# A change to a kernel

A Trainium2 kernel in raw Bass. Each change is traced through the code before it is run; then its result is given, and at the end why.

## The inputs

From the reference program:

~~~python
kernel_name = 'mk_flamingo_gated_d1_seqx_r4_f1fa02'
~~~

The reference program's inputs, by name, type and shape:

~~~text
x: float32 [4, 512, 512]
ctx_2048: float32 [4, 512, 512]
g_xattn: float32 [1]
g_ffn: float32 [1]
L0_xattn_ln_w: float32 [512]
L0_xattn_ln_b: float32 [512]
L0_xattn_wq: float32 [2048, 512]
L0_xattn_wq_scale: float32 []
L0_xattn_q_in_scale: float32 [512]
L0_xattn_wqx: float32 [2048, 512]
L0_xattn_wqx_scale: float32 []
L0_xattn_qx_in_scale: float32 [512]
L0_xattn_wk: float32 [1024, 512]
L0_xattn_wk_scale: float32 []
L0_xattn_k_in_scale: float32 [512]
L0_xattn_wv: float32 [1024, 512]
L0_xattn_wv_scale: float32 []
L0_xattn_v_in_scale: float32 [512]
L0_xattn_w_kv_x: float32 [2048, 512]
L0_xattn_qln_w: float32 [128]
L0_xattn_qln_b: float32 [128]
L0_xattn_kln_w: float32 [128]
L0_xattn_kln_b: float32 [128]
L0_xattn_qxln_w: float32 [128]
L0_xattn_qxln_b: float32 [128]
L0_xattn_kxln_w: float32 [128]
L0_xattn_kxln_b: float32 [128]
L0_xattn_wproj: float32 [512, 4096]
L0_xattn_proj_w_scale: float32 []
L0_xattn_proj_in_scale: float32 []
L0_xattn_proj_smooth: float32 [4096]
L0_ffn_w_gate_up: float32 [4096, 512]
L0_ffn_w_down: float32 [512, 2048]
~~~

## The kernel

This version passes the check below. Parts that the changes do not touch are left out, as marked.

~~~python
from contextlib import ExitStack
import concourse.bass as bass
from concourse import mybir
ALU = mybir.AluOpType
ACT = mybir.ActivationFunctionType
AX = mybir.AxisListType.X
F32 = mybir.dt.float32
F16 = mybir.dt.float16
BF16 = mybir.dt.bfloat16
U16 = mybir.dt.uint16
RMAX = bass.bass_isa.ReduceOp.max
EPS = 1e-5
MAGIC = 12582912.0
NB, S, DM, D, NG = 4, 512, 512, 128, 8
NT = NB * 4
NIT = NB * NG
SLOTS = 16
NSLOT = NIT * SLOTS
# ... lines 19 to 24 left out
FIRST, PAST = -28, NSLOT + 20
PVLAG = 9
PVS = ((0,), (1,), (2, 3), ())
GEMM_AT = 7
TILES = ((0, 0), (0, 1), (1, 0), (1, 1), (2, 0), (2, 1), (3, 0), (3, 1))
# ... lines 30 to 39 stand in the diff
SCALE_AT = {"sum": 303, "whole": 308, "fac": 310}
FLAG_AT = {"sum": 306, "whole": 324, "fac": 326}
# ... lines 42 to 60 left out
def tiles_at(n, step=0):
    it, j = divmod(n - GEMM_AT + 2 * SLOTS, SLOTS)
    return [(it, *TILES[j // 2])] if j % 2 == step and 0 <= it < NIT else []
def heads_at(n):
    out = []
    for o in range(6):
        it, j = divmod(n - HEADS_AT[o] + SLOTS, SLOTS)
        if j == 0 and 0 <= it < NIT:
# ... lines 69 to 75 stand in the diff
        it, j = divmod(n - after - TILE_LOAD[t] + 2 * SLOTS, SLOTS)
        if j == 0 and 0 < it < NG:
            out.append((it, t))
    return out
def prep_at(n, what):
    return [(it, t) for it, t in tiles_of(n, PREP[what]) if t < 4]
# ... lines 82 to 84 left out
    it, j = divmod(n - KV_AT[what] + 2 * SLOTS, SLOTS)
    return [it] if j == 0 and 0 < it < NG else []
def x_steps(n, what):
    b, at = divmod(n, NG * SLOTS)
# ... lines 89 to 91 left out
def out_at(n):
    hc, t = divmod(n - PVLAG, 4)
    return [hc] if 0 <= hc < NHC and t == 2 else []
def pairs_at(n, when):
    pair, j = divmod(n - when, 8)
    return [pair] if j == 0 and 0 <= pair < NHC // 2 else []
def stored(pairs, i):
    return 16 * ((pairs - i + 2) // 3)
SUMS = [("sum", "wgu", j, j) for j in range(32)] + [("sum", "wd", j, 32 + j) for j in range(16)]
SPLITS = [("split", "wp", j, j) for j in range(32)]
JOBS = [t for i in range(16) for t in SUMS[3 * i:3 * i + 3] + SPLITS[2 * i:2 * i + 2]]
# ... lines 103 to 105 left out
LAST_SPLIT = max(m for m, job in enumerate(JOBS) if job[0] == "split")
LAST_SUM = max(m for m, job in enumerate(JOBS) if job[0] == "sum")
def job_slots():
    scale = JOBS.index(("scale", None, 0, 0))
    at = {JOBS_FROM + m * 8 // 3: m for m in range(scale)}
# ... lines 111 to 114 left out
def job_tables():
    value, before = {}, {}
# ... lines 117 to 123 left out
    for m, (what, _, _, _) in enumerate(JOBS):
        i = (K0 + m) % 2
        before[m] = (store.get(i), summed.get(i))
# ... lines 127 to 135 left out
        elif what == "split":
            for name in ("l_hi", "l_lo", f"l_st{i}", "l_ab"):
                up(name, m)
# ... lines 139 to 144 stand in the diff
        now = [("AB"[half], it * 4 + tt) for it, tt, half in tiles_at(n)]
        now += [("T", it * 6 + o) for it, o in heads_at(n)]
        now += [("X", 4 * b + kt) for b, kt in x_steps(n, "turn")]
        now += [("W", it) for it in kv_at(n, "whole")] + [("C", b) for b, _ in x_steps(n, "cxw")]
        now += [("S", 0)] * (n == SCALE_AT["whole"]) + [("F", 0)] * (n == FLAG_AT["whole"])
        order += [(n, use) for use in now]
    bank, older = {}, {}
    last = {k: ("X0", 0) for k in range(4)}
    turn = [5, 6, 7, 0, 1, 2, 3]
    for n, use in order:
# ... lines 155 to 158 left out
        bank[use] = k
        if k in last:
            older[use] = last[k]
        last[k] = use
    return bank, older, [last[k] for k in range(4)]
BANK, OLDER, RAMP_LAST = ring_tables()
# ... lines 165 to 172 left out
    def wait_ge(self, sem, value):
        if value > self.passed.get(sem, 0):
            self.passed[sem] = value
            self.e.wait_ge(self.sems[sem], value)
    def done(self, instruction):
        self.links += 1
        instruction.then_inc(self.sems[self.name], 1)
        self.e.wait_ge(self.sems[self.name], self.links)
SEMS = (
    "const x_ld ctx_ld w_ld0 w_ld1 raw_ld0 raw_ld1 raw_ld2 w_st0 w_st1 cat_st0 cat_st1 cat_st2 l_st0 l_st1 "
# ... lines 183 to 190 stand in the diff
).split()
def flamingo(nc, x, ctx, w4, wkv, lnp, insc, hln, smooth, scal, wp, wgu, wd, ident, out):
    ws = nc.dram_tensor("ws", (NG, 128, 8192), F16, kind="Internal").ap()
    catd = nc.dram_tensor("catd", (NB, 128, 32, S), F16, kind="Internal").ap()
    wpld = nc.dram_tensor("wpld", (128, 32, 512), F16, kind="Internal").ap()
    wgt = nc.dram_tensor("wgt", (128, 32, 512), BF16, kind="Internal").ap()
    wdt = nc.dram_tensor("wdt", (128, 16, 512), BF16, kind="Internal").ap()
    with ExitStack() as top:
        psum = top.enter_context(nc.psum_tensor("psum", [128, 8, 512], F32))
        def sbt(stack, name, shape, dt):
            return stack.enter_context(nc.sbuf_tensor(name, shape, dt))
# ... lines 202 to 206 left out
        ratio = c("ratio", [128, 4, 6])
# ... lines 208 to 214 left out
        wmean, magic = c("wmean", [128, 3, 5]), c("magic", [128, 1])
# ... lines 216 to 223 left out
        raw = [c(f"raw{i}", [128, 768]) for i in range(3)]
# ... lines 225 to 232 left out
        xh = [a(f"xh{i}", [128, 4, 6, 128]) for i in range(2)]
        ast, bst = [a(f"ast{i}", [128, 2, 6]) for i in range(2)], [a(f"bst{i}", [128, 6]) for i in range(2)]
        ars, brs = [a(f"ars{i}", [128, 2, 4]) for i in range(2)], [a(f"brs{i}", [128, 2, 2]) for i in range(2)]
        y32 = [a(f"y32_{i}", [128, 512]) for i in range(2)]
        qk = [a(f"qk{i}", [128, 6, 2, 512], F16) for i in range(2)]
        first = qk[1][:, 0, 0, :].bitcast(F32)
# ... lines 239 to 248 left out
        cy = [a(f"cy{i}", [128, 1024], BF16) for i in range(3)]
# ... lines 250 to 267 left out
        wgs = xqt[:].rearrange("p a b c -> p (a b c)").rearrange("p (k n) -> p k n", k=4)
        cat = [wbt[:, i, :].rearrange("p (k n) -> p k n", k=32) for i in range(2)]
        xr2 = [raw[i][:, 0:512] for i in range(2)]
        late_src = {"wgu": wgu, "wd": wd, "wp": wp}
        SB = lambda n: psum[:, n % 4, :]
        OB = psum[:, 4, :]
        PJ = psum[:, 0, :]
        TR = psum[:, 1, :].bitcast(BF16)
        DN = psum[:, 2, :]
# ... lines 277 to 280 left out
        XBANK = lambda b, kt: psum[:, BANK["X", 4 * b + kt], :] if b > 0 else psum[:, kt, :]
        def out_place(hc):
            it, s = divmod(hc, 4)
            b, g = divmod(it, NG)
            return it, s, b, s // 2 * 16 + g * 2 + s % 2
        def pt_part(n):
# ... lines 287 to 294 stand in the diff
                                ("cat_st2", stored(NHC // 2, 2))):
                q.wait_ge(name, value)
        def weights_over(q):
            q.wait_ge("gb", NIT * 4)
            q.wait_ge("cx_lo", NB * 4)
            q.wait_ge("l_ab", JV["l_ab", LAST_SPLIT])
            for m in (len(JOBS) - 2, len(JOBS) - 1):
                q.wait_ge(f"l_st{(K0 + m) % 2}", JV[f"l_st{(K0 + m) % 2}", m])
        def sp_program(handle):
# ... lines 304 to 308 left out
            def load_ctx(b):
                q.wait_ge("x_tr", 4 * b + 4)
                e.dma_start(xt[:], ctx[b]).then_inc(s["ctx_ld"], 16)
            def load_raw(it, t):
                k = place_of(it, t)
                q.wait_ge("w_dn", k - 2)
                src = wkv[it][:, (t - 4) * 512:(t - 3) * 512] if t >= 4 else w4[it][:, t * 768:(t + 1) * 768]
                e.dma_start(raw[k % 3][:, 0:src.shape[1]], src).then_inc(s[f"raw_ld{k % 3}"], 16)
            def store_w(it, k):
                cols = slice(k * 1024, (k + 1) * 1024)
                q.wait_ge("w_dn", it * 6 + 6)
                e.dma_start(ws[it][:, cols], wbt[:, it % 2, cols]).then_inc(s[f"w_st{it % 2}"], 16)
            def load_w(it, k):
                cols = slice(k * 1024, (k + 1) * 1024)
# ... lines 323 to 344 left out
            def store_job(m):
                what, src, j, _ = JOBS[m]
                i = (K0 + m) % 2
                if what == "tern":
                    q.wait_ge("l_t2", JV["l_t2", m])
                    dst = wgt if src == "wgu" else wdt
                    e.dma_start(dst[:, j, :], raw[i][:, 512:768].bitcast(BF16)).then_inc(s[f"l_st{i}"], 16)
                elif what == "split":
                    q.wait_ge("l_lo", JV["l_lo", m])
                    e.dma_start(wpld[:, j], raw[i][:, 512:768].bitcast(F16)).then_inc(s[f"l_st{i}"], 16)
            def load_cat(u):
                b, h = divmod(u, 2)
                if u >= 2:
                    q.wait_ge("pj", 2 * (u - 2) + 2)
# ... lines 359 to 385 stand in the diff
                nw, j = divmod(n + 8 + 2 * SLOTS, SLOTS)
                if j < 8 and NG <= nw < NIT:
                    load_w(nw, j)
                for pair in pairs_at(n, OUT_AT["store"]):
                    _, _, b, ft = out_place(2 * pair)
                    q.wait_ge("o_q", 2 * pair + 2)
                    e.dma_start(catd[b][:, ft:ft + 2, :], cy[pair % 3][:].bitcast(F16).rearrange(
                        "p (f t) -> p f t", f=2)).then_inc(s[f"cat_st{pair % 3}"], 16)
                for it, t in tiles_of(n, 0):
# ... lines 395 to 401 stand in the diff
                for b, _ in x_steps(n, "ctx"):
                    load_ctx(b)
# ... lines 404 to 406 left out
                m = JOB_AT.get(n - 3, -1)
                if m >= 0:
# ... lines 409 to 426 stand in the diff
            for T in range(NT + 2):
                if 0 < T < NT and T % 2 == 1 and T // 2 + 2 < NT // 2:
                    load_cat(T // 2 + 2)
                if T + 2 < NT:
                    load_x2(T + 2)
# ... lines 432 to 437 left out
        def pe_program(handle):
            q = Queue(handle, "pe_own", s)
            e = q.e
            def read(kind, i):
                if kind == "A":
# ... lines 443 to 449 stand in the diff
                    q.wait_ge("xy", 16)
                elif kind == "X":
                    q.wait_ge("xy", 4 * i + 4)
                elif kind == "W":
                    q.wait_ge("wxf", i + 1)
                elif kind == "C":
                    q.wait_ge("cxf", i + 1)
# ... lines 457 to 459 left out
                if use in OLDER:
                    read(*OLDER[use])
# ... lines 462 to 474 stand in the diff
                free_bank(("S", 0))
                q.wait_ge("l_r", 1)
                e.matmul(psum[:, BANK["S", 0], 0:2], ones[:], wsc[:, 0:2], start=True, stop=True).then_inc(s["l_ar"], 1)
# ... lines 478 to 482 left out
            def x_turn(b, kt):
                bank = XBANK(b, kt)
# ... lines 485 to 487 left out
                for t in range(4):
                    q.wait_ge("x_n", 4 * b + t + 1)
                    ins = e.transpose(bank[:, t * 128:(t + 1) * 128], xt[:, t, kt * 128:(kt + 1) * 128], idf[:])
                ins.then_inc(s["x_tr"], 1)
            def gemm(it, tt, part):
                b, i, n = it // NG, it % 2, it * 4 + tt
                xv = xq[b % 2][:].bitcast(F16)
                if part == 0:
# ... lines 496 to 502 stand in the diff
                    free_bank(("B", n))
                if part < 3 and tt == 0:
                    q.wait_ge("x_q", xq_value(b, (0, 1, 3)[part]))
                if part == 3 and tt == 0:
                    q.wait_ge("cx_lo", 4 * b + 4)
                    if b == 0:
                        q.wait_ge("w_dn", it * 6 + 6)
                bank = psum[:, BANK["A" if part < 2 else "B", n], :]
                ts = slice(tt * 128, (tt + 1) * 128)
                if part < 3:
                    for v, o0, c0, c1 in ([(0, 0, 0, 256)], [(1, 256, 256, 512)],
                                          [(2, 0, 512, 640), (3, 128, 640, 768)])[part]:
                        for kt in range(4):
                            for h in range(2):
                                ins = e.matmul(bank[:, o0:o0 + c1 - c0], xv[:, v, kt * 512 + tt * 128:kt * 512 + (tt + 1) * 128],
                                               wb[i][:, h, kt, c0:c1], start=kt == 0 and h == 0, stop=kt == 3 and h == 1)
                        if v == 1:
                            ins.then_inc(s["ga"], 1)
                else:
                    for kt in range(4):
                        for k, (u, w) in enumerate(((0, 0), (0, 1), (1, 0))):
                            ins = e.matmul(bank[:, 256:512], ctxh[:, u, kt, ts], wkvb[i][:, w, kt, :],
                                           start=kt == 0 and k == 0, stop=kt == 3 and k == 2)
                    ins.then_inc(s["gb"], 1)
            def head(it, o):
# ... lines 528 to 534 stand in the diff
            def scores(n):
                it, sl_ = divmod(n, SLOTS)
                att, h, st = sl_ // 8, sl_ // 4 % 2, sl_ % 4
                i, jq, jk = it % 2, att * 2 + h, 4 + att
                q.wait_ge("hd_lo", it * 6 + max(HEAD_ORDER.index(jq), HEAD_ORDER.index(jk)) + 1)
                q.wait_ge("lo", n - 3)
# ... lines 541 to 543 left out
                for k, (u, w) in enumerate(((0, 0), (0, 1), (1, 0))):
                    ins = e.matmul(SB(n), qk[i][:, jq, u, ss], qk[i][:, jk, w, :], start=k == 0, stop=k == 2)
                ins.then_inc(s["scores"], 1)
            def pv(hc, t):
                it, att = hc // 4, hc % 4 // 2
                if t == 0:
                    for k in range(4):
                        q.wait_ge(f"tr{k}", 16 * (hc + 1))
                    q.wait_ge("vx_lo", it * 4 + 4)
                    q.wait_ge("o_y", hc)
                src, v = pt[hc % 2], vv[it % 3]
                for k, (u, w) in enumerate(((0, 0), (0, 1), (1, 0))):
                    ins = e.matmul(OB, v[:, t, u, att, :], src[:, w, t, :], start=t == 0 and k == 0, stop=t == 3 and k == 2)
                if t == 3:
                    ins.then_inc(s["pv"], 1)
            flag_value = []
            def project(T, k0, k1):
# ... lines 561 to 567 stand in the diff
                        q.wait_ge("flag", 1)
                        flag_value.append(e.value_load(flag[0:1, 0:1], min_val=0, max_val=1))
# ... lines 570 to 578 left out
            def turn_h1(T):
# ... lines 580 to 582 left out
                for kt in range(4):
                    ins = e.transpose(TR[:, kt * 128:(kt + 1) * 128], h1b[:, kt * 128:(kt + 1) * 128], idb[:])
                ins.then_inc(s["h1_tr"], 1)
            def gate_up(T, k):
# ... lines 587 to 593 stand in the diff
                        ins = e.matmul(dst, h1t[T % 2][:, kt, :], wgs[:, kt, c0:c0 + 512], start=kt == 0, stop=kt == 3)
                ins.then_inc(s["gu"], 1)
            def turn_h2(T, half_):
# ... lines 597 to 599 left out
                for k in range(8):
                    c0 = half_ * 1024 + k * 128
                    ins = e.transpose(TR2[:, k * 128:(k + 1) * 128], hq[:, c0:c0 + 128], idb[:])
                ins.then_inc(s["h2_tr"], 1)
            def down(T):
# ... lines 605 to 607 left out
                for k in range(16):
                    ins = e.matmul(DN, hqt[T % 2][:, k, :], wds[:, k, :], start=k == 0, stop=k == 15)
# ... lines 610 to 617 stand in the diff
                hc, t = divmod(n - PVLAG, 4)
                if 0 <= hc < NHC:
                    for u in PVS[t]:
                        pv(hc, u)
                for step in range(2):
                    for it, tt, half in tiles_at(n, step):
# ... lines 624 to 630 left out
                for b, _ in x_steps(n, "cxw"):
# ... lines 632 to 640 left out
            for T in range(NT + 2):
# ... lines 642 to 657 left out
                if T == 0:
                    q.wait_ge("o_y", NHC)
# ... lines 660 to 666 stand in the diff
                if 0 < T < NT:
                    turn_h1(T)
        def dve_program(handle):
            q = Queue(handle, "dve_own", s)
            e = q.e
            def factor(bank, whole, fac, kind, n):
# ... lines 673 to 687 left out
            def head_sums(it, t):
                k = place_of(it, t)
                r, h = raw[k % 3], 2 if t >= 4 else 5
                src = r[:, 0:512].rearrange("p (k n) -> p k n", k=2)[:, :, 0:128] if t >= 4 else \
                    r[:, 0:640].rearrange("p (k n) -> p k n", k=5)
                q.wait_ge(f"raw_ld{k % 3}", JV[f"raw_ld{k % 3}", k])
                q.wait_ge("wc", k - 2)
                return e.tensor_reduce(wmean[:, k % 3, 0:h], src, AX, ALU.add)
# ... lines 696 to 703 stand in the diff
                                       apply_absolute_value=True)
                if t == 5:
                    q.done(last)
                    e.tensor_tensor(wmx[:, it, 0:1], wmx[:, it, 2:3], wmx[:, it, 3:4], ALU.max).then_inc(s["wxp"], 1)
            def kv_factor(it):
                k = place_of(it, 4) % 3
                factor(WBANK(it), wmx[:, it, 1:2], wfa[:, it:it + 1], "wx", it)
                q.wait_ge("wxf", it + 1)
                q.wait_ge("wx_pt", 2 * it + 2)
                e.tensor_scalar(wmean[:, k:k + 2, 0:2], wmean[:, k:k + 2, 0:2], -1.0 / D, wfa[:, it:it + 1],
                                ALU.mult, ALU.mult).then_inc(s["wm"], 2)
# ... lines 715 to 730 left out
            def x_quant(b, k):
                part, step = divmod(k, 5)
# ... lines 733 to 754 left out
            def v_lo(it, tt):
                n, ix = it * 4 + tt, it % 3
                bank = psum[:, BANK["B", n], :]
                q.wait_ge("vh", n + 1)
                e.scalar_tensor_tensor(vv[ix][:, tt, 1], bank.rearrange("p (a b) -> p a b", a=2)[:, :, 128:256], VSCALE,
                                       vv[ix][:, tt, 0], ALU.mult, ALU.subtract).then_inc(s["vx_lo"], 1)
            def stats_a(it, tt):
# ... lines 762 to 764 left out
                bank = psum[:, BANK["A", n], :].rearrange("p (a h i) -> p a i h", a=2, h=2)
                e.bn_stats(ast[n % 2][:, 0, :], bank[:, 0])
                e.bn_stats(ast[n % 2][:, 1, :], bank[:, 1]).then_inc(s["a_st"], 1)
            def stats_b(it, tt):
# ... lines 769 to 771 left out
                bank = psum[:, BANK["B", n], :].rearrange("p (h i) -> p i h", h=2)
# ... lines 773 to 780 left out
            def norm_b(it, tt):
                n = it * 4 + tt
                q.wait_ge("vh", n + 1)
                q.wait_ge("b_rs", n + 1)
                q.wait_ge("hd_tr", (it - 1) * 6)
                e.tensor_tensor(xh[it % 2][:, tt, 4:6, :],
                                psum[:, BANK["B", n], :].rearrange("p (h i) -> p h i", h=2)[:, :, 0:128],
                                brs[n % 2][:, 1, :].unsqueeze(2).broadcast_to([128, 2, 128]),
                                ALU.mult).then_inc(s["b_n"], 1)
            def row_max(n):
                q.wait_ge("scores", n + 1)
                q.wait_ge("exp", n - 7)
                e.tensor_reduce(nmx[:, n % 8:n % 8 + 1], SB(n), AX, ALU.max, negate=True).then_inc(s["mx"], 1)
            def recip(n):
                k = slice(n % 8, n % 8 + 1)
                q.wait_ge("exp", n + 1)
                e.reciprocal(psm[:, k], psm[:, k]).then_inc(s["rc"], 1)
            def lo(n):
                k = n % 4
                q.wait_ge("hi", n + 1)
                e.scalar_tensor_tensor(pp[k][:, 1, :], SB(n), prs[:, n % 8:n % 8 + 1], pp[k][:, 0, :],
# ... lines 802 to 815 stand in the diff
                ins.then_inc(s["o_w"], 1)
            def job(m):
                what, src, j, _ = JOBS[m]
                i = (K0 + m) % 2
                f, o = raw[i][:, 0:512], raw[i][:, 512:768]
                if what in ("sum", "scale"):
                    return
                stored, summed = JB[m]
                if what == "tern":
                    ob = o.bitcast(BF16)[:, 0:512]
                    q.wait_ge("l_t1", JV["l_t1", m])
                    q.wait_ge(f"l_st{i}", JV[f"l_st{i}", stored])
# ... lines 828 to 843 left out
                    q.done(e.tensor_scalar(wsc[:, k:k + 1], psum[:, BANK["S", 0], k - 4:k - 3], 1.0 / size, EPS, ALU.mult, ALU.max))
# ... lines 845 to 918 left out
            for v in range(4):
                e.tensor_tensor(ysc[:, v, :], rins[:, v, :], lnp_s[:, 0:4], ALU.mult)
                ins = e.tensor_tensor(ybi[:, v, :], rins[:, v, :], lnp_s[:, 4:8], ALU.mult)
# ... lines 922 to 929 left out
            for h, v in enumerate(RATIO_OF):
                e.tensor_scalar(ratio[:, :, h], insc_s[:, v, :], cm[:, v:v + 1], (1.0, 1.0, 1.0, 8.0)[v], ALU.mult, ALU.mult)
# ... lines 932 to 934 left out
            q.wait_ge("pre_a", 1)
            e.tensor_tensor(cproj[:], cproj[:], tg[:, 0:1], ALU.mult)
# ... lines 937 to 949 stand in the diff
            q.wait_ge("pre_f", 1)
            q.done(e.tensor_scalar(hf[:], hf[:], float(D) ** -0.25, None, ALU.mult))
# ... lines 952 to 974 stand in the diff
                    if half == 0:
                        stats_a(it, tt)
                    else:
                        stats_b(it, tt)
            for n in range(FIRST, PAST):
                if 0 <= n - 1 < NSLOT:
                    recip(n - 1)
                if 0 <= n < NSLOT:
                    row_max(n)
                if 0 <= n - 2 < NSLOT:
# ... lines 985 to 991 stand in the diff
                    head_means(it, kt)
                for it, t in kv_prep_at(n, "part"):
                    kv_part(it, t)
                for it in kv_at(n, "fac"):
                    kv_factor(it)
# ... lines 997 to 1006 left out
                for b, _ in x_steps(n, "cxf"):
# ... lines 1008 to 1029 left out
        def act_program(handle):
            q = Queue(handle, "act_own", s)
            e = q.e
            def x_turned(b, kt, v):
                q.wait_ge("x_tr", 4 * b + kt + 1)
                q.wait_ge("const_ready", 1)
                if b >= 2 and kt == 0:
# ... lines 1037 to 1053 stand in the diff
                q.wait_ge("gb", (it - 1) * 4)
                q.wait_ge(f"w_st{i}", 128 * (it // 2))
                e.activation(wb[i][:, 0, kt, :], raw[k % 3][:], ACT.Copy).then_inc(s["w_hi"], 1)
            def kv_mid(it, t):
                k = place_of(it, t)
                q.wait_ge("wm", k + 1)
                r = raw[k % 3][:, 0:512].rearrange("p (k n) -> p k n", k=2)
                for kt in range(2):
                    e.activation(r[:, kt, 0:128], r[:, kt, 0:128], ACT.Identity, bias=wmean[:, k % 3, kt:kt + 1],
                                 scale=wfa[:, it:it + 1])
                e.activation(r[:, :, 128:256], r[:, :, 128:256], ACT.Copy, scale=wfa[:, it:it + 1]).then_inc(s["wc"], 1)
            def kv_hi(it, t):
                k, i = place_of(it, t), it % 2
                q.wait_ge("wc", k + 1)
                q.wait_ge("gb", (it - 1) * 4)
                q.wait_ge(f"w_st{i}", 128 * (it // 2))
                e.activation(wkvb[i][:, 0, 2 * t - 8:2 * t - 6], raw[k % 3][:, 0:512].rearrange("p (k n) -> p k n", k=2),
                             ACT.Copy).then_inc(s["w_hi"], 1)
            def ctx_mid(b, kt):
                q.wait_ge("cxf", b + 1)
                e.activation(xt[:, kt, :], xt[:, kt, :], ACT.Copy, scale=cfa[:, b:b + 1]).then_inc(s["cx_md"], 1)
            def ctx_hi(b, kt):
                q.wait_ge("cx_md", 4 * b + kt + 1)
                q.wait_ge("gb", b * NG * 4)
                e.activation(ctxh[:, 0, kt, :], xt[:, kt, :], ACT.Copy).then_inc(s["cx_hi"], 1)
            def v_hi(it, tt):
                n, ix = it * 4 + tt, it % 3
                bank = psum[:, BANK["B", n], :]
                q.wait_ge("b_st", n + 1)
# ... lines 1083 to 1088 stand in the diff
                q.wait_ge("hd_tr", n + 1)
                q.wait_ge("hd_lo", n - 1)
                e.activation(y32[n % 2][:], psum[:, BANK["T", n], :], ACT.Identity, bias=hb[:, vec:vec + 1],
                             scale=hw[:, vec:vec + 1]).then_inc(s["y32"], 1)
            def exps(n):
                k = slice(n % 8, n % 8 + 1)
                q.wait_ge("mx", n + 1)
                q.wait_ge("sc", n - 7)
                e.activation(SB(n), SB(n), ACT.Exp, bias=nmx[:, k], accum_out=psm[:, k]).then_inc(s["exp"], 1)
            def scale(n):
# ... lines 1099 to 1102 left out
            def hi(n):
# ... lines 1104 to 1106 left out
            def o_out(hc):
# ... lines 1108 to 1112 left out
                e.activation(cy[hc // 2 % 3][:, hc % 2 * 512:(hc % 2 + 1) * 512], OB, ACT.Copy,
                             scale=f).then_inc(s["o_y"], 1)
            def job(m):
# ... lines 1116 to 1118 left out
                if what == "sum":
                    q.wait_ge(f"raw_ld{i}", JV[f"raw_ld{i}", K0 + m])
                    e.activation(f, f, ACT.Abs, accum_out=wsum[:, col:col + 1]).then_inc(s["l_sum"], 1)
                elif what == "tern":
                    k = 6 if src == "wgu" else 7
                    q.wait_ge(f"raw_ld{i}", JV[f"raw_ld{i}", K0 + m])
                    q.wait_ge("l_sc", 1)
                    e.activation(f, f, ACT.Identity, bias=magic[:], scale=wsc[:, k:k + 1]).then_inc(s["l_t1"], 1)
                elif what == "split":
                    q.wait_ge("l_lo", JV["l_lo", m])
                    e.activation(f, o.bitcast(F16)[:, 0:512], ACT.Abs, accum_out=lsum[:, j:j + 1]).then_inc(s["l_ab"], 1)
# ... lines 1130 to 1156 stand in the diff
                    scale(n - 1)
                if 0 <= n < NSLOT:
                    exps(n)
                if 0 <= n - 1 < NSLOT:
                    hi(n - 1)
                for hc in out_at(n):
                    o_out(hc)
# ... lines 1164 to 1169 stand in the diff
                    x_turned(b, kt, 0)
                    x_turned(b, kt, 1)
# ... lines 1172 to 1181 stand in the diff
                    kv_mid(it, t)
                for it, t in kv_prep_at(n, "hi"):
                    kv_hi(it, t)
# ... lines 1185 to 1221 left out
        def pool_program(handle):
            q = Queue(handle, "pool_own", s)
            e = q.e
# ... lines 1225 to 1237 stand in the diff
                f = kfac[it % 4]
                q.wait_ge("cxf", b + 1)
                q.wait_ge("wxf", g + 1)
                q.wait_ge("o_y", (it - 3) * 4)
                e.tensor_scalar(f[:, 0:1], cmx[:, b, 1:2], wmx[:, g, 1:2], 2.0 ** -20, ALU.mult, ALU.mult)
                q.done(e.tensor_scalar(f[:, 1:2], cfa[:, b:b + 1], wfa[:, g:g + 1], 1.0, ALU.mult, ALU.mult))
                e.tensor_scalar(eps6[it % 4][:, 5:6], f[:, 1:2], f[:, 1:2], EPS * D, ALU.mult, ALU.mult)
                e.tensor_scalar(f[:, 2:4], aco[:, 16 + 2 * g:18 + 2 * g], f[:, 0:1], 8.0,
                                ALU.mult, ALU.mult).then_inc(s["gf"], 1)
# ... lines 1247 to 1249 left out
            def w_lo(it, kt):
                k, i = place_of(it, kt), it % 2
                q.wait_ge("w_hi", k + 1)
                e.tensor_tensor(wb[i][:, 1, kt, :], raw[k % 3][:], wb[i][:, 0, kt, :], ALU.subtract).then_inc(s["w_dn"], 1)
            def kv_lo(it, t):
                k, i, h = place_of(it, t), it % 2, slice(2 * t - 8, 2 * t - 6)
                q.wait_ge("w_hi", k + 1)
                e.tensor_tensor(wkvb[i][:, 1, h], raw[k % 3][:, 0:512].rearrange("p (k n) -> p k n", k=2),
                                wkvb[i][:, 0, h], ALU.subtract).then_inc(s["w_dn"], 1)
# ... lines 1259 to 1271 left out
            def rstd_a(it, tt):
                n = it * 4 + tt
                rs = ars[n % 2]
                q.wait_ge("a_st", n + 1)
                q.wait_ge("a_n", n - 1)
                q.wait_ge("gf", it + 1)
                q.done(e.tensor_tensor(rs[:, 0, :].rearrange("p (a h) -> p a h", h=2),
                                       ast[n % 2][:].rearrange("p a (h k) -> p a h k", k=3)[:, :, :, 2],
                                       eps6[it % 4][:, 0:4].rearrange("p (a h) -> p a h", h=2), ALU.add))
                e.tensor_tensor(rs[:, 1, :], rs[:, 0, :], mhalf[:, 0:4], ALU.pow).then_inc(s["a_rs"], 1)
            def rstd_b(it, tt):
# ... lines 1283 to 1289 stand in the diff
                e.tensor_tensor(rs[:, 1, :], rs[:, 0, :], mhalf[:, 0:2], ALU.pow).then_inc(s["b_rs"], 1)
            def head_hi(it, o):
                j, n = HEAD_ORDER[o], it * 6 + o
                q.wait_ge("y32", n + 1)
                q.wait_ge("scores", (it - 1) * SLOTS)
                e.tensor_scalar(qk[it % 2][:, j, 0, :], y32[n % 2][:], 1.0, 1.0, ALU.mult,
                                ALU.mult).then_inc(s["hd_hi"], 1)
            def head_lo(it, o):
                j, n = HEAD_ORDER[o], it * 6 + o
# ... lines 1299 to 1308 stand in the diff
                i = (K0 + m) % 2
                if what == "split":
                    q.wait_ge(f"raw_ld{i}", JV[f"raw_ld{i}", K0 + m])
                    e.tensor_scalar(wps[:, j, :], raw[i][:, 0:512], 1.0, 1.0, ALU.mult, ALU.mult).then_inc(s["l_hi"], 1)
            q.wait_ge("pre_v", 1)
            q.done(e.partition_all_reduce(rcm[:], cm[:], 128, RMAX))
            e.partition_all_reduce(hm[:], ha[:], 128, RMAX).then_inc(s["pre_p"], 1)
# ... lines 1316 to 1331 stand in the diff
                    if half == 0:
                        rstd_a(it, tt)
                    else:
                        rstd_b(it, tt)
# ... lines 1336 to 1341 stand in the diff
                for it in kv_at(n, "spread"):
                    w_spread(it)
                for it, kt in prep_at(n, "lo"):
                    w_lo(it, kt)
                for it, t in kv_prep_at(n, "lo"):
# ... lines 1347 to 1410 left out
~~~

## The check

Each version is built for the chip and then run in the instruction-level simulator with its race detector on. The run must end, and the outputs must be finite and agree with the reference within bounds. A version can fail by a data race, a semaphore race, a deadlock, NaN or inf, wrong values, a read of memory that it has not written, or a refusal by the build. The simulator fills memory that was never written with NaN and refuses most reads of bytes that still belong to an earlier tile.

## Change 1, to the kernel above

~~~diff
--- before.py
+++ after.py
@@ -30,10 +30,12 @@
 HEADS_AT = (9, 12, 14, 16, 18, 22)
 FACTORS_AT = 7
 TILE_LOAD = (-8, -4, -3, -1, -13, -12)
-PREP = {"mean": 2, "near": 3, "far": 4, "hi": 5, "lo": 6}
+PREP = {"mean": 2, "rest": 3, "hi": 4, "lo": 5}
 KV_AT = {"spread": -10, "whole": -9, "fac": -8}
 KV_PREP = {"part": 2, "mid": 6, "hi": 7, "lo": 8}
 STORE_W = 8
+ACT_NORM = 9 * 4
+WG_AT, CAT_AT, X2_AT = (444, 488), (472, 496), 506
 RAMP = -4
 OUT_AT = {"clip": 17, "field": 18, "step": 19, "add": 20, "sub": (21, 23), "store": 26}
 JOBS_FROM, TERN_FROM = 92, 309
@@ -69,7 +71,7 @@
             out.append((it, o))
     return out
 def place_of(it, t):
-    return it * 6 + (t if it == 0 else (t + 2) % 6)
+    return it * 6 + ((0, 3, 4, 5, 1, 2)[t] if it == 0 else (t + 2) % 6)
 def tiles_of(n, after):
     out = []
     for t in (4, 5, 0, 1, 2, 3):
@@ -139,6 +141,9 @@
             store[i] = summed[i] = m
     return value, before
 JV, JB = job_tables()
+def wait_b_n(q, tiles):
+    q.wait_ge("b_n", min(tiles, ACT_NORM))
+    q.wait_ge("b_na", tiles - ACT_NORM)
 def ring_tables():
     order = []
     for n in range(FIRST, PAST):
@@ -183,8 +188,8 @@
     "wg_ld wd_ld wpl_ld cat_ld0 cat_ld1 x2_ld0 x2_ld1 o_st0 o_st1 "
     "pre_v pre_p pre_a pre_h pre_r pre_f pre_w const_ready x_mv x_rs x_n x_tr xy x_w x_q "
     "cx_pt cxp cxs cxw cxf cx_md cx_hi cx_lo wxp wxs wxw wxf wx_pt wm wc w_hi w_dn gf "
-    "ga gb vh vx_lo a_st b_st a_rs b_rs a_n b_n hd_tr y32 hd_hi hd_lo "
-    "scores mx exp rc sc hi lo tr0 tr1 tr2 tr3 pv o_y o_w o_q "
+    "ga gb vh vx_lo a_st b_st a_rs b_rs a_n b_n b_na hd_tr y32 hd_hi hd_lo "
+    "scores mx exp rc sc hi lo tr0 tr1 tr2 tr3 pv o_y o_c o_w o_q "
     "l_sum l_r l_ar l_sc l_t1 l_t2 l_hi l_lo l_ab l_fr l_fa flag "
     "id_b pj x1 f_mv f_rs h1b h1_tr h1t gu sl hh hx h2m hq m3 h2_tr hqt dn fin "
     "pe_own dve_own act_own pool_own sp_own"
@@ -287,8 +292,9 @@
             return pt[n // 4 % 2][:].rearrange("p u t s -> p (u t) s")[:, :, n % 4 * 128:(n % 4 + 1) * 128]
         s = {name: top.enter_context(nc.semaphore("s_" + name)) for name in SEMS}
         def attention_over(q):
+            wait_b_n(q, NIT * 4)
             for name, value in (("pv", NHC), ("o_q", NHC), ("lo", NSLOT), ("hi", NSLOT), ("exp", NSLOT),
-                                ("vx_lo", NIT * 4), ("hd_lo", NIT * 6), ("a_n", NIT * 4), ("b_n", NIT * 4),
+                                ("vx_lo", NIT * 4), ("hd_lo", NIT * 6), ("a_n", NIT * 4),
                                 ("x_q", xq_value(NB - 1, 3)),
                                 ("tr0", NSLOT * 4), ("tr1", NSLOT * 4), ("tr2", NSLOT * 4), ("tr3", NSLOT * 4),
                                 ("cat_st0", stored(NHC // 2, 0)), ("cat_st1", stored(NHC // 2, 1)),
@@ -359,27 +365,33 @@
                 for i in range(3):
                     q.wait_ge(f"cat_st{i}", stored((b + 1) * NG * 2, i))
                 e.dma_start(cat[u % 2][:], catd[b][:, :, h * 256:(h + 1) * 256]).then_inc(s[f"cat_ld{u % 2}"], 16)
+            def load_cat_part(u, k):
+                q.wait_ge("gb", (NIT - 1 + u) * 4)
+                for i in range(3):
+                    q.wait_ge(f"cat_st{i}", stored(NG * 2, i))
+                e.dma_start(cat[u][:, 4 * k:4 * k + 4, :], catd[0][:, 4 * k:4 * k + 4, u * 256:(u + 1) * 256]).then_inc(
+                    s[f"cat_ld{u}"], 16)
             def load_x2(T):
                 q.wait_ge("x1", T - 1)
                 e.dma_start(xr2[T % 2], x[T * 128:(T + 1) * 128, :]).then_inc(s[f"x2_ld{T % 2}"], 16)
-            def load_wg(i):
-                q.wait_ge("gb", (NIT - NG * (1 - i)) * 4)
+            def load_wg(c):
+                q.wait_ge("gb", (NIT - NG * (c < 8)) * 4)
                 for m in (len(JOBS) - 2, len(JOBS) - 1):
                     q.wait_ge(f"l_st{(K0 + m) % 2}", JV[f"l_st{(K0 + m) % 2}", m])
-                e.dma_start(wgs[:, 2 * i:2 * i + 2, :], wgt[:, 16 * i:16 * i + 16, :].rearrange(
-                    "p (k c) n -> p k (c n)", k=2)).then_inc(s["wg_ld"], 16)
+                e.dma_start(wgs[:, c // 4, c % 4 * 1024:(c % 4 + 1) * 1024].rearrange("p (c n) -> p c n", c=2),
+                            wgt[:, 2 * c:2 * c + 2, :]).then_inc(s["wg_ld"], 16)
             for dst, src in ((idf[:], ident), (lnp_s[:], lnp), (insc_s[:], insc), (hln_s[:], hln),
                              (smo_s[:], smooth), (scal_s[:], scal)):
                 e.dma_start(dst, src).then_inc(s["const"], 16)
             load_x(0)
-            for t in range(4):
-                load_raw(0, t)
-            load_ctx(0)
+            load_raw(0, 0)
             load_raw(0, 4)
             load_raw(0, 5)
+            load_raw(0, 1)
+            load_ctx(0)
+            load_raw(0, 2)
+            load_raw(0, 3)
             load_raw(1, 4)
-            for k in range(8):
-                store_w(0, k)
             for n in range(FIRST, PAST):
                 if 0 <= n - 3 < NSLOT:
                     turn(n - 3)
@@ -395,7 +407,7 @@
                     load_raw(it, t)
                 for k in range(8):
                     it, at = divmod(n - STORE_W - k + 2 * SLOTS, SLOTS)
-                    if at == 0 and 0 < it < NG:
+                    if at == 0 and 0 <= it < NG:
                         store_w(it, k)
                 for b, _ in x_steps(n, "load"):
                     load_x(b)
@@ -409,18 +421,15 @@
                     store_job(m)
                     if m + 2 < len(JOBS):
                         load_job(m + 2)
-                if n == NSLOT - SLOTS:
-                    q.wait_ge("gb", (NIT - 1) * 4)
-                    load_cat(0)
-                elif n == NSLOT - SLOTS + 3:
-                    load_wg(0)
-                elif n == NSLOT - SLOTS + 12:
-                    q.wait_ge("l_ab", JV["l_ab", LAST_SPLIT])
-                    load_x2(0)
-                    load_x2(1)
-                    load_wg(1)
+                for i in range(2):
+                    if 0 <= n - WG_AT[i] < 8:
+                        load_wg(8 * i + n - WG_AT[i])
+                    if 0 <= n - CAT_AT[i] < 8:
+                        load_cat_part(i, n - CAT_AT[i])
+                    if n == X2_AT + i:
+                        q.wait_ge("l_ab", JV["l_ab", LAST_SPLIT])
+                        load_x2(i)
             weights_over(q)
-            load_cat(1)
             attention_over(q)
             e.dma_start(wds[:], wdt).then_inc(s["wd_ld"], 16)
             e.dma_start(wpl[:], wpld).then_inc(s["wpl_ld"], 16)
@@ -443,7 +452,7 @@
                     q.wait_ge("a_n", i + 1)
                 elif kind == "B":
                     q.wait_ge("vx_lo", i + 1)
-                    q.wait_ge("b_n", i + 1)
+                    wait_b_n(q, i + 1)
                 elif kind == "T":
                     q.wait_ge("y32", i + 1)
                 elif kind == "X0":
@@ -462,13 +471,13 @@
             def w_whole(it):
                 if it:
                     free_bank(("W", it))
-                else:
-                    q.wait_ge("cxf", 1)
                 q.wait_ge("wxs", it + 1)
                 e.matmul(WBANK(it), ones[:], spread[:], start=True, stop=True).then_inc(s["wxw"], 1)
             def c_whole(b):
                 if b:
                     free_bank(("C", b))
+                else:
+                    q.wait_ge("wxf", 1)
                 q.wait_ge("cxs", b + 1)
                 e.matmul(CBANK(b), ones[:], spread[:], start=True, stop=True).then_inc(s["cxw"], 1)
             def scale_whole():
@@ -496,7 +505,7 @@
                     free_bank(("A", n))
                     if tt == 0:
                         if b == 0:
-                            q.wait_ge("w_dn", it * 6 + (6 if it else 4))
+                            q.wait_ge("w_dn", it * 6 + 6)
                         else:
                             q.wait_ge(f"w_ld{i}", 128 * ((it - NG) // 2 + 1))
                 if part == 2:
@@ -528,7 +537,10 @@
                 j, n = HEAD_ORDER[o], it * 6 + o
                 free_bank(("T", n))
                 bank = psum[:, BANK["T", n], :]
-                q.wait_ge("a_n" if j < 4 else "b_n", it * 4 + 4)
+                if j < 4:
+                    q.wait_ge("a_n", it * 4 + 4)
+                else:
+                    wait_b_n(q, it * 4 + 4)
                 for tt in range(4):
                     ins = e.transpose(bank[:, tt * 128:(tt + 1) * 128], xh[it % 2][:, tt, j, :], idf[:])
                 ins.then_inc(s["hd_tr"], 1)
@@ -561,7 +573,7 @@
                 u = T // 2
                 rows = cat[u % 2][:, :, T % 2 * 128:(T % 2 + 1) * 128]
                 if k0 == 0:
-                    q.wait_ge(f"cat_ld{u % 2}", 16 * (u // 2 + 1))
+                    q.wait_ge(f"cat_ld{u % 2}", 128 + 16 * (u // 2))
                     q.wait_ge("x1", T)
                     if T == 0:
                         q.wait_ge("l_hi", JV["l_hi", LAST_SPLIT])
@@ -587,7 +599,7 @@
                 n = T * 4 + k
                 pa, pu = AB[n % 2]
                 q.wait_ge("h1t", T + 1)
-                q.wait_ge("wg_ld", 32)
+                q.wait_ge("wg_ld", 256)
                 q.wait_ge("hh", n - 1)
                 for dst, c0 in ((pa, k * 512), (pu, 2048 + k * 512)):
                     for kt in range(4):
@@ -610,8 +622,8 @@
                 ins.then_inc(s["dn"], 1)
             for kt in range(4):
                 x_turn(0, kt)
+            w_whole(0)
             c_whole(0)
-            w_whole(0)
             for n in range(FIRST, PAST):
                 if 0 <= n < NSLOT:
                     scores(n)
@@ -660,7 +672,7 @@
                     q.wait_ge("y32", NIT * 6)
                     q.wait_ge("vx_lo", NIT * 4)
                     q.wait_ge("a_n", NIT * 4)
-                    q.wait_ge("b_n", NIT * 4)
+                    wait_b_n(q, NIT * 4)
                 if 0 <= T - 1 < NT:
                     for k in range(4):
                         gate_up(T - 1, k)
@@ -696,8 +708,14 @@
             def head_means(it, t):
                 k = place_of(it, t)
                 q.done(head_sums(it, t))
-                e.scalar_tensor_tensor(wmean[:, k % 3, :], wmean[:, k % 3, :], -1.0 / D, ratio[:, t, 0:5],
-                                       ALU.mult, ALU.mult).then_inc(s["wm"], 1)
+                q.done(e.scalar_tensor_tensor(wmean[:, k % 3, :], wmean[:, k % 3, :], -1.0 / D, ratio[:, t, 0:5],
+                                              ALU.mult, ALU.mult))
+                for v in range(2):
+                    cols = raw[k % 3][:, v * 256:(v + 1) * 256].rearrange("p (h n) -> p h n", h=2)
+                    ins = e.scalar_tensor_tensor(cols, cols, ratio[:, t, 2 * v:2 * v + 1],
+                                                 wmean[:, k % 3, 2 * v:2 * v + 2].unsqueeze(2).broadcast_to([128, 2, 128]),
+                                                 ALU.mult, ALU.add)
+                ins.then_inc(s["wm"], 1)
             def kv_part(it, t):
                 head_sums(it, t).then_inc(s["wx_pt"], 1)
                 last = e.tensor_reduce(wmx[:, it, t - 2:t - 1], raw[place_of(it, t) % 3][:, 0:512], AX, ALU.max,
@@ -802,14 +820,12 @@
                                        ALU.mult, ALU.subtract).then_inc(s["lo"], 1)
             def out_step(pair, step):
                 y, tmp = cy[pair % 3][:], cc[:]
-                q.wait_ge("o_y", 2 * pair + 2)
-                q.wait_ge("o_w", 4 * pair + step)
+                q.wait_ge("o_c", pair + 1)
+                q.wait_ge("o_w", 3 * pair + step)
                 if step == 0:
-                    ins = e.tensor_scalar(y, y, 448.0, -448.0, ALU.min, ALU.max)
-                elif step == 1:
                     q.wait_ge("o_q", 2 * pair)
                     ins = e.tensor_scalar(tmp.bitcast(U16), y.bitcast(U16), 0x7F80, None, ALU.bitwise_and)
-                elif step == 2:
+                elif step == 1:
                     ins = e.tensor_scalar(tmp, tmp, 24.0, 0.375, ALU.mult, ALU.max)
                 else:
                     ins = e.tensor_tensor(y, y, tmp, ALU.add)
@@ -937,13 +953,14 @@
             e.reciprocal(cv2[:], cv2[:])
             e.reciprocal(hf[:], hm2[:]).then_inc(s["const_ready"], 1)
             q.wait_ge("const_ready", 1)
+            kv_part(0, 4)
+            kv_part(0, 5)
             head_means(0, 0)
-            head_means(0, 1)
-            head_means(0, 2)
             e.tensor_tensor(hr2[:, 0:2], hf[:, 0:2], hm2[:, 2:4], ALU.mult)
             e.tensor_tensor(hr2[:, 2:4], hf[:, 2:4], hm2[:, 0:2], ALU.mult).then_inc(s["pre_r"], 1)
             for t in range(4):
                 x_norm(0, t)
+            kv_factor(0)
             for col, v in ((0, 0), (1, 0), (2, 1), (3, 1), (4, 2)):
                 for i in range(4):
                     e.tensor_scalar(eps6[i][:, col:col + 1], cv2[:, v:v + 1], EPS * D, None, ALU.mult)
@@ -952,23 +969,24 @@
             e.scalar_tensor_tensor(hw[:], hln_s[:, :, 0], float(D) ** 0.5, hf[:], ALU.mult, ALU.mult)
             e.tensor_tensor(hb[:], hln_s[:, :, 1], hf[:], ALU.mult).then_inc(s["pre_w"], 1)
             x_quant_first(0)
-            head_means(0, 3)
+            head_means(0, 1)
             for kt in range(4):
                 ctx_part(0, kt)
             ctx_max(0)
             x_quant_first(1)
+            head_means(0, 2)
             ctx_factor(0)
-            kv_part(0, 4)
-            kv_part(0, 5)
             x_quant_first(2)
-            kv_factor(0)
+            head_means(0, 3)
             x_quant_first(3)
             def norms(n):
                 for it, tt, half in tiles_at(n):
                     if half == 0:
                         norm_a(it, tt)
+                    elif it * 4 + tt < ACT_NORM:
+                        norm_b(it, tt)
+                        v_lo(it, tt)
                     else:
-                        norm_b(it, tt)
                         v_lo(it, tt)
             def stats(n):
                 for it, tt, half in tiles_at(n):
@@ -985,7 +1003,7 @@
                     lo(n - 2)
                 for tiles, at in ((stats, n - 1), (norms, n - 2)) if n < RAMP else ((norms, n - 2), (stats, n - 1)):
                     tiles(at)
-                for k, step in enumerate(("clip", "field", "step", "add")):
+                for k, step in enumerate(("field", "step", "add")):
                     for pair in pairs_at(n, OUT_AT[step]):
                         out_step(pair, k)
                 for it, kt in prep_at(n, "mean"):
@@ -1037,17 +1055,13 @@
                     q.wait_ge("gb", (b - 1) * NG * 4)
                 e.activation(xq[b % 2][:, v, kt * 512:(kt + 1) * 512], XBANK(b, kt), ACT.Identity,
                              bias=ybi[:, v, kt:kt + 1], scale=ysc[:, v, kt:kt + 1]).then_inc(s["xy"], 1)
-            def w_mid(it, kt, first, last):
+            def w_mid(it, kt):
                 k = place_of(it, kt)
                 q.wait_ge("wm", k + 1)
-                for h in range(first, last):
-                    cols = raw[k % 3][:, h * 128:(h + 1) * 128]
-                    if h < 5:
-                        ins = e.activation(cols, cols, ACT.Identity, bias=wmean[:, k % 3, h:h + 1], scale=ratio[:, kt, h:h + 1])
-                    else:
-                        ins = e.activation(cols, cols, ACT.Copy, scale=ratio[:, kt, h:h + 1])
-                if last == 6:
-                    ins.then_inc(s["wc"], 1)
+                e.activation(raw[k % 3][:, 512:640], raw[k % 3][:, 512:640], ACT.Identity, bias=wmean[:, k % 3, 4:5],
+                             scale=ratio[:, kt, 4:5])
+                e.activation(raw[k % 3][:, 640:768], raw[k % 3][:, 640:768], ACT.Copy,
+                             scale=ratio[:, kt, 5:6]).then_inc(s["wc"], 1)
             def w_hi(it, kt):
                 k, i = place_of(it, kt), it % 2
                 q.wait_ge("wc", k + 1)
@@ -1083,6 +1097,15 @@
                 q.wait_ge("pv", 4 * (it - 3) + 4)
                 e.activation(vv[ix][:, tt, 0], bank.rearrange("p (a b) -> p a b", a=2)[:, :, 128:256], ACT.Copy,
                              scale=VSCALE).then_inc(s["vh"], 1)
+            def norm_b(it, tt):
+                n = it * 4 + tt
+                q.wait_ge("vx_lo", n + 1)
+                q.wait_ge("b_rs", n + 1)
+                q.wait_ge("hd_tr", (it - 1) * 6)
+                bank = psum[:, BANK["B", n], :]
+                e.activation(xh[it % 2][:, tt, 4, :], bank[:, 0:128], ACT.Copy, scale=brs[n % 2][:, 1, 0:1])
+                e.activation(xh[it % 2][:, tt, 5, :], bank[:, 256:384], ACT.Copy,
+                             scale=brs[n % 2][:, 1, 1:2]).then_inc(s["b_na"], 1)
             def head_y(it, o):
                 n = it * 6 + o
                 vec = HEAD_VEC[HEAD_ORDER[o]]
@@ -1130,27 +1153,21 @@
             q.wait_ge("const", 96)
             e.activation(tg[:], scal_s[:, 6:8], ACT.Tanh).then_inc(s["pre_a"], 1)
             q.wait_ge("const_ready", 1)
-            for t in range(2):
-                w_mid(0, t, 0, 6)
-                w_hi(0, t)
+            w_mid(0, 0)
+            w_hi(0, 0)
             for kt in range(4):
                 x_turned(0, kt, 0)
-            for kt in range(4):
-                x_turned(0, kt, 1)
-            w_mid(0, 2, 0, 6)
-            w_hi(0, 2)
-            for kt in range(4):
-                x_turned(0, kt, 2)
-            w_mid(0, 3, 0, 6)
-            w_hi(0, 3)
-            for kt in range(4):
-                x_turned(0, kt, 3)
+            for t in (4, 5):
+                kv_mid(0, t)
+                kv_hi(0, t)
+            for v in range(1, 4):
+                for kt in range(4):
+                    x_turned(0, kt, v)
+                w_mid(0, v)
+                w_hi(0, v)
             for kt in range(4):
                 ctx_mid(0, kt)
                 ctx_hi(0, kt)
-            for t in (4, 5):
-                kv_mid(0, t)
-                kv_hi(0, t)
             q.wait_ge("pre_w", 1)
             for n in range(FIRST, PAST):
                 if 0 <= n - 1 < NSLOT:
@@ -1164,6 +1181,9 @@
                 for it, tt, half in tiles_at(n - 1):
                     if half == 1:
                         v_hi(it, tt)
+                for it, tt, half in tiles_at(n - 2):
+                    if half == 1 and it * 4 + tt >= ACT_NORM:
+                        norm_b(it, tt)
                 for it, o in heads_at(n):
                     head_y(it, o)
                 for b, kt in x_steps(n, "turn"):
@@ -1172,10 +1192,8 @@
                 for b, kt in x_steps(n - 1, "turn"):
                     x_turned(b, kt, 2)
                     x_turned(b, kt, 3)
-                for it, kt in prep_at(n, "near"):
-                    w_mid(it, kt, 0, 3)
-                for it, kt in prep_at(n, "far"):
-                    w_mid(it, kt, 3, 6)
+                for it, kt in prep_at(n, "rest"):
+                    w_mid(it, kt)
                 for it, kt in prep_at(n, "hi"):
                     w_hi(it, kt)
                 for it, t in kv_prep_at(n, "mid"):
@@ -1225,13 +1243,13 @@
             def w_spread(it):
                 q.wait_ge("wxp", it + 1)
                 q.wait_ge("wxw", it)
-                q.wait_ge("cxw", 1)
+                if it:
+                    q.wait_ge("cxw", 1)
                 e.tensor_scalar(spread[:], idf[:], wmx[:, it, 0:1], 1.0, ALU.mult, ALU.mult).then_inc(s["wxs"], 1)
             def c_spread(b):
                 q.wait_ge("cxp", b + 1)
                 q.wait_ge("cxw", b)
-                if b:
-                    q.wait_ge("wxw", NG)
+                q.wait_ge("wxw", NG if b else 1)
                 e.tensor_scalar(spread[:], idf[:], cmx[:, b, 0:1], 1.0, ALU.mult, ALU.mult).then_inc(s["cxs"], 1)
             def group_factors(it):
                 b, g = divmod(it, NG)
@@ -1283,7 +1301,7 @@
                 n = it * 4 + tt
                 rs = brs[n % 2]
                 q.wait_ge("b_st", n + 1)
-                q.wait_ge("b_n", n - 1)
+                wait_b_n(q, n - 1)
                 q.wait_ge("gf", it + 1)
                 q.done(e.tensor_tensor(rs[:, 0, :], bst[n % 2][:].rearrange("p (h k) -> p h k", k=3)[:, :, 2],
                                        eps6[it % 4][:, 4:6], ALU.add))
@@ -1299,10 +1317,14 @@
                 q.wait_ge("hd_hi", n + 1)
                 e.tensor_tensor(qk[it % 2][:, j, 1, :], y32[n % 2][:], qk[it % 2][:, j, 0, :],
                                 ALU.subtract).then_inc(s["hd_lo"], 1)
+            def out_clip(pair):
+                y = cy[pair % 3][:]
+                q.wait_ge("o_y", 2 * pair + 2)
+                e.tensor_scalar(y, y, 448.0, -448.0, ALU.min, ALU.max).then_inc(s["o_c"], 1)
             def out_sub(hc):
                 half_ = slice(hc % 2 * 512, (hc % 2 + 1) * 512)
                 y, tmp = cy[hc // 2 % 3][:, half_], cc[:, half_]
-                q.wait_ge("o_w", hc // 2 * 4 + 4)
+                q.wait_ge("o_w", hc // 2 * 3 + 3)
                 e.tensor_tensor(y.bitcast(F16), y, tmp, ALU.subtract).then_inc(s["o_q"], 1)
             def job(m):
                 what, _, j, _ = JOBS[m]
@@ -1316,16 +1338,17 @@
             x_rstd(0)
             q.wait_ge("pre_r", 1)
             e.tensor_tensor(hf[:], hr2[:], root[:], ALU.pow).then_inc(s["pre_f"], 1)
-            for t in range(3):
-                w_lo(0, t)
+            w_spread(0)
+            w_lo(0, 0)
+            kv_lo(0, 4)
+            kv_lo(0, 5)
             c_spread(0)
+            w_lo(0, 1)
+            group_factors(0)
+            w_lo(0, 2)
             w_lo(0, 3)
-            w_spread(0)
             for kt in range(4):
                 ctx_lo(0, kt)
-            group_factors(0)
-            kv_lo(0, 4)
-            kv_lo(0, 5)
             for n in range(FIRST, PAST):
                 ph, j = divmod(n, SLOTS)
                 for it, tt, half in tiles_at(n - 1):
@@ -1336,6 +1359,8 @@
                 for it, o in heads_at(n - 1):
                     head_hi(it, o)
                     head_lo(it, o)
+                for pair in pairs_at(n, OUT_AT["clip"]):
+                    out_clip(pair)
                 for k in range(2):
                     for pair in pairs_at(n, OUT_AT["sub"][k]):
                         out_sub(2 * pair + k)
~~~

### Trace

1. Hunks in order.
- Schedule constants: PREP becomes mean/rest/hi/lo. ACT_NORM=36, WG_AT, CAT_AT and X2_AT are new.
- `place_of`: item order for `it == 0`, hence `raw` and `wmean` slots.
- `wait_b_n` and semaphores `b_na`, `o_c`. `attention_over` and the PE reads use the helper.
- SP: `load_cat_part`, 16-part `load_wg`, prologue load order, `store_w(0)` moved into the loop, x2 loads at 506 and 507.
- PE: `w_whole(0)` before `c_whole(0)`, the `w_dn` wait, `cat_ld` and `wg_ld` values.
- DVE: `head_means` scales columns 0:512. `out_step` has three steps. The prologue is reordered, and `norm_b` runs only below tile 36.
- ACT: shorter `w_mid`, new `norm_b`, reordered prologue.
- Pool: spread waits, `wait_b_n`, `out_clip`, `out_sub` value, reordered prologue.

2. First-item places: t=0→0, 4→1, 5→2, 1→3, 2→4, 3→5. SP loads 0, 4, 5, 1, ctx, 2, 3, then (1,4) at place 6. The `w_dn` thresholds are none, none, none, 1, 2, 3, 4. ACT runs items 0, 4, 5, 1, 2, 3, and Pool `w_lo`/`kv_lo` match. DVE `wm` gives 1 from `head_means(0,0)`, 3 after `kv_factor(0)`, then 4, 5, 6. `kv_factor` uses `place_of(0,4) % 3 = 1`, so `wmean[:,1:3]` matches places 1 and 2. Counts and slots agree.

3. Can the prologue cycle? `kv_factor(0)` needs the W matmul. PE issues it after `x_turn`, and `x_turn` needs the `x_norm` calls, which precede `kv_factor`. Pool reaches `w_spread(0)` after `pre_r`, also earlier on DVE. ACT `kv_mid` then has `wm` 2 and 3, and `kv_lo` gives `w_dn` 3. `head_means(0,1)` needs `w_dn` 1 and `wc` 1, both available. `ctx_factor(0)` needs `c_spread(0)`, which Pool issues after `kv_lo(0,5)`. ACT issues x version 1 before `w_mid(0,1)`, version 2 before `w_mid(0,2)` and version 3 before `w_mid(0,3)`. DVE has produced `wm` 4 before `x_quant_first(1)`, 5 before `x_quant_first(2)` and 6 before `x_quant_first(3)`. No cycle appears.

4. `spread` and its PSUM bank: W is written first. `c_spread(0)` waits `wxw` 1, and PE waits `wxf` 1 before writing C. `w_spread(1)` waits `wxw` 1 and `cxw` 1. Could the first gemm overwrite a bank `ctx_factor` still reads? It waits `w_dn` 6. That needs `head_means(0,3)`, which DVE issues after `ctx_factor(0)`, whose result `cxf` Pool also awaits in `group_factors(0)` before `w_lo(0,2)`. The gate closes it.

5. `head_means`: the sum and the product each pass through `q.done`, so both readers of `wmean` are fenced. This matters because the Trainium skill's VectorE page says DRAIN does not protect a same-engine read-after-write. The two in-place operations touch columns 0:256 and 256:512, so they are disjoint. Shapes are [128,2,128] against a broadcast [128,2,1], with an fp32 [128,1] scalar.
Is one ratio valid for two heads? The `RATIO_OF` line is left out. But gemm uses version 0 for columns 0:256 and version 1 for 256:512, and eps6 uses versions 0,0,1,1,2. Both agree. ACT finishes 512:768 after `wm`, then `w_hi` waits `wc`, so all columns are ordered.

6. Steady order: kv mid of t=5 is at -12+6=-6 and rest of t=0 at -8+3=-5. kv lo of t=5 is at -4 and lo of t=0 at -3. t=3 has mean 1, rest 2, hi 3, lo 4. Place order is kept. `store_w(0,k)` runs at n=-24+k, inside FIRST=-28. `load_raw(1,0)` in slot -24 needs `w_dn` 6, which the Pool prologue supplies. w_st0 still reaches 128 before item 2.

7. ACT `norm_b`, first trip tile 36 (it 9, tt 0). DVE skips its norm but runs `v_lo`, incrementing `vx_lo` to 37. ACT waits `vx_lo` 37, `b_rs` 37 and `hd_tr` 48. DVE `v_lo` needs `vh` 37, which ACT issued a slot earlier. DVE's preceding `recip(n-1)`, `row_max(n)` and `lo(n-2)` use ACT results issued before this `norm_b`. No cycle.
Bank use is stats, then `v_hi`, then `v_lo`, then ACT norm, with semaphore ordering, so DVE and ACT do not collide. PE waits `b_n` 36 plus `b_na` 1 before reuse. Middle tile 80 gives 36 and 45; the last gives 36 and 92. xh[it%2] is protected by `(it-1)*6`. Pool's `brs` reuse asks for n-1 tiles, hence the read of tile n-2. Columns 0:128 and 256:384 equal the old view. The first lines of `stats_b` are left out; the reader of bst is still Pool, signalled by `b_rs`.

8. Output: the clip is now on Pool in SBUF bf16. It waits `o_y` 2p+2 and increments `o_c`. Field waits `o_c` p+1, `o_w` 3p and `o_q` 2p. Step waits 3p+1 and add 3p+2; sub waits 3p+3. For pair 0 that is 0,1,2,3 and for pair 63 189,190,191,192. ACT's second half is issued at 8p+15, clip at 8p+17, and the last store at 530, below 532. Direct and transitive waits remain.

9. `load_wg`: c=0 fills row 0 columns 0:1024 from wgt 0:2. c=7 fills row 1 columns 3072:4096 from 14:16. c=15 fills row 3 from 30:32. This matches the old 8 blocks per row. The total is 256, as PE waits. Gates are gb 96 for the lower half and 128 for the upper.
Could SP at 444 await an l_st store it has not issued? The tern spacing line is left out. With the printed 8/3 spacing, the scale job and 48 terns from 309 end at 437 and are stored at 440, before 444. No printed line contradicts that, though it stays a risk.

10. Cat: part k fills rows 4k:4k+4, and eight parts make 128. u=0 waits gb 124, after item 30; u=1 waits 128, after item 31. The upper gemm is issued at 485, before 496. Batch 0 stores are awaited. Later u=2 needs 144 and u=3 needs 144, matching `128 + 16*(u//2)`. x2 loads at 506/507 follow the l_st waits at 444 and carry `l_ab`.

11. The riskiest new access is ACT's late B-bank read; `q.wait_ge("vx_lo", n + 1)` and PE's `wait_b_n` close it. The unseen tern spacing at slot 444 is the remaining doubt, as a possible deadlock. No fault follows from the printed lines, so the forecast is a pass.

Verdict before the run: it passes the check (chance of passing: 83 in 100).

### Result

The version passed the check. It also gave the right result on a Trainium2 chip.

## Why change 1 passed

A near version failed with a data race:

~~~text
PsumBankConflict: PSUM bank conflict (core 0): Activation READ(psum) and the earlier DVE READ(psum) both use PSUM bank 7, partitions 0-31, and nothing orders them: the earlier instruction is DVE instruction #1001 and engine Activation is only synchronized with DVE instructions through #999.
[cut]
~~~

From that version to this one:

~~~diff
--- before.py
+++ after.py
@@ -1100,4 +1100,5 @@
             def norm_b(it, tt):
                 n = it * 4 + tt
+                q.wait_ge("vx_lo", n + 1)
                 q.wait_ge("b_rs", n + 1)
                 q.wait_ge("hd_tr", (it - 1) * 6)
@@ -1178,10 +1179,10 @@
                 for hc in out_at(n):
                     o_out(hc)
+                for it, tt, half in tiles_at(n - 1):
+                    if half == 1:
+                        v_hi(it, tt)
                 for it, tt, half in tiles_at(n - 2):
                     if half == 1 and it * 4 + tt >= ACT_NORM:
                         norm_b(it, tt)
-                for it, tt, half in tiles_at(n - 1):
-                    if half == 1:
-                        v_hi(it, tt)
                 for it, o in heads_at(n):
                     head_y(it, o)
~~~

The riskiest change moves `norm_b` for tiles from 36 on to ACT, while `v_lo` stays on DVE. Both read the B bank of tile n, and both run two slots after the tile's own slot. Two engines may not touch one PSUM bank and quadrant unordered. The PSUM skill page counts reads against reads, and the message reports exactly that pair, READ against READ.

The line that holds is `q.wait_ge("vx_lo", n + 1)` in ACT's `norm_b`, because `v_lo` is what increments `vx_lo`. The near version lacked it. Its `q.wait_ge("b_rs", n + 1)` proves only that `stats_b` had finished, through `b_st`, and says nothing of `v_lo`. The message's DVE instruction #1001 is likely `v_lo`. ACT's knowledge through #999 likely comes from the `mx` wait in `exps`, since `row_max` and `lo` precede `v_lo` in a slot.

The swapped loops change nothing here. B tiles come every 4 slots, so `tiles_at(n - 1)` and `tiles_at(n - 2)` never both give one. In the earlier kernel DVE ran both `norm_b` and `v_lo`, and ACT's `v_hi` was ordered by `b_st` and `vh`. Bank reuse by PE is covered by `vx_lo` and `wait_b_n`.

The trace in hindsight. The forecast was right. Step 7 decided it: it listed `vx_lo` 37 for tile 36 and the order stats, `v_hi`, `v_lo`, ACT norm, and step 11 named the guarding line. The counts recompute: `hd_tr` 48, `b_na` 45 for tile 80 and 92 for the last, `o_w` 189 to 192 for pair 63, `cat_ld` 144. Step 9 rested on left-out tern spacing, and step 10's slot 485 on left-out gemm calls; the second-step slot of that tile is 486, and both precede 496. The pass settles step 9's deadlock doubt and the prologue doubt of step 3 for the simulator; the chip run gave the right result too.

To carry over. When one of two readers of a PSUM bank moves to another engine, check that one read is ordered after the other's completion, here by a wait on the other reader's own completion semaphore; a wait on an earlier stage of the same tile does not order the two reads.
